# Update phase: the scalar-output contraction transposed into two column halves, with a fold matmul and a reordered Vector step

A Trainium2 kernel in raw Bass, reviewed for correctness before it was run.

## The reference

~~~python
import numpy as np
import jax
import jax.numpy as jnp
def _softmax(x, axis=-1):
    return jax.nn.softmax(x, axis=axis)
def _gelu(x):
    return jax.nn.gelu(x, approximate=True)
def _silu(x):
    return jax.nn.silu(x)
def _sigmoid(x):
    return jax.nn.sigmoid(x)
def _layernorm(x, axis=-1, eps=1e-05):
    m = jnp.mean(x, axis=axis, keepdims=True)
    v = jnp.var(x, axis=axis, keepdims=True)
    return (x - m) / jnp.sqrt(v + eps)
def _scatter_add(tgt, idx, src, axis=0):
    return tgt.at[idx].add(src)
def _segment_sum(src, seg, n):
    return jax.ops.segment_sum(src, seg, n)
kernel_name = 'mk_gnn_preln_d1_gnn_r32_729cb2'
def setup_inputs(seed: int=0):
    np.random.seed(seed)
    _w = jnp.asarray
    def _rec_inputs():
        import jax
        import jax.numpy as jnp
        _gk = jax.random.key(seed)
        x = -1.686e-05 + 1 * jax.random.normal(jax.random.fold_in(_gk, 1), (3125, 160), jnp.float32)
        src = jax.random.randint(jax.random.fold_in(_gk, 2), (50000,), 0, 3125, jnp.int32)
        dst = jnp.minimum((3125 * jax.random.uniform(jax.random.fold_in(_gk, 3), (50000,)) ** 2.0).astype(jnp.int32), 99999)
        _o = jnp.argsort(dst, stable=True)
        src = src[_o]
        dst = dst[_o]
        edge_attr_4 = 0.0007022 + 0.999661 * jax.random.normal(jax.random.fold_in(_gk, 11), (50000, 4), jnp.float32)
        node_vec1 = -0.00915711 + 0.999674 * jax.random.normal(jax.random.fold_in(_gk, 13), (3125, 1), jnp.float32)
        return (x, src, dst, edge_attr_4, node_vec1)
    x, src, dst, edge_attr_4, node_vec1 = _rec_inputs()
    def _L0_gnn_setup():
        import jax, jax.numpy as jnp
        import numpy as np
        MUL0, MUL1 = (64, 32)
        INV_SQRT3 = 1.0 / np.sqrt(3.0)
        def _split(x):
            return (x[:, :MUL0], x[:, MUL0:].reshape(x.shape[0], MUL1, 3))
        def _merge(o0, o1):
            return jnp.concatenate([o0, o1.reshape(o1.shape[0], -1)], axis=-1)
        def _tp(x0, x1, y0, y1, w000, w011, w101, w110):
            fan0 = x0.shape[1] * y0.shape[1] + x1.shape[1] * y1.shape[1]
            fan1 = x0.shape[1] * y1.shape[1] + x1.shape[1] * y0.shape[1]
            out0 = (jnp.einsum('eu,ev,uvw->ew', x0, y0, w000) + INV_SQRT3 * jnp.einsum('euk,evk,uvw->ew', x1, y1, w110)) / np.sqrt(fan0)
            out1 = (jnp.einsum('eu,evk,uvw->ewk', x0, y1, w011) + jnp.einsum('euk,ev,uvw->ewk', x1, y0, w101)) / np.sqrt(fan1)
            return (out0, out1)
        def _lin(x0, x1, w0, w1):
            return (x0 @ w0 / np.sqrt(x0.shape[1]), jnp.einsum('euk,uv->evk', x1, w1) / np.sqrt(x1.shape[1]))
        key = jax.random.key(seed)
        ks = jax.random.split(key, 20)
        N, E = (50000, 15625)
        inp = {'node_features': jax.random.normal(ks[0], (N, MUL0 + 3 * MUL1), dtype=jnp.float32), 'edge_index': jax.random.randint(ks[1], (2, E), 0, N, dtype=jnp.int64), 'edge_attr_tensor': jax.random.normal(ks[2], (E, 4), dtype=jnp.float32), 'node_attr_scalar_raw': jax.random.normal(ks[3], (N, 1), dtype=jnp.float32), 'wm000': jax.random.normal(ks[4], (MUL0, 1, MUL0), dtype=jnp.float32), 'wm011': jax.random.normal(ks[5], (MUL0, 1, MUL1), dtype=jnp.float32), 'wm101': jax.random.normal(ks[6], (MUL1, 1, MUL1), dtype=jnp.float32), 'wm110': jax.random.normal(ks[7], (MUL1, 1, MUL0), dtype=jnp.float32), 'lm0': jax.random.normal(ks[8], (MUL0, MUL0), dtype=jnp.float32), 'lm1': jax.random.normal(ks[9], (MUL1, MUL1), dtype=jnp.float32), 'wu000': jax.random.normal(ks[10], (MUL0, MUL0, MUL0), dtype=jnp.float32), 'wu011': jax.random.normal(ks[11], (MUL0, MUL1, MUL1), dtype=jnp.float32), 'wu101': jax.random.normal(ks[12], (MUL1, MUL0, MUL1), dtype=jnp.float32), 'wu110': jax.random.normal(ks[13], (MUL1, MUL1, MUL0), dtype=jnp.float32), 'lu0': jax.random.normal(ks[14], (MUL0, MUL0), dtype=jnp.float32), 'lu1': jax.random.normal(ks[15], (MUL1, MUL1), dtype=jnp.float32)}
        return inp
    _L0_gnn_all = _L0_gnn_setup()
    _L0_gnn_in = {k: v for k, v in _L0_gnn_all.items() if k in ('wm000', 'wm011', 'wm101', 'wm110', 'lm0', 'lm1', 'wu000', 'wu011', 'wu101', 'wu110', 'lu0', 'lu1')}
    del _L0_gnn_all
    return {'x': x, 'src': src, 'dst': dst, 'edge_attr_4': edge_attr_4, 'node_vec1': node_vec1, 'L0_gnn_wm000': _L0_gnn_in['wm000'], 'L0_gnn_wm011': _L0_gnn_in['wm011'], 'L0_gnn_wm101': _L0_gnn_in['wm101'], 'L0_gnn_wm110': _L0_gnn_in['wm110'], 'L0_gnn_lm0': _L0_gnn_in['lm0'], 'L0_gnn_lm1': _L0_gnn_in['lm1'], 'L0_gnn_wu000': _L0_gnn_in['wu000'], 'L0_gnn_wu011': _L0_gnn_in['wu011'], 'L0_gnn_wu101': _L0_gnn_in['wu101'], 'L0_gnn_wu110': _L0_gnn_in['wu110'], 'L0_gnn_lu0': _L0_gnn_in['lu0'], 'L0_gnn_lu1': _L0_gnn_in['lu1']}
def reference(x, src, dst, edge_attr_4, node_vec1, L0_gnn_wm000, L0_gnn_wm011, L0_gnn_wm101, L0_gnn_wm110, L0_gnn_lm0, L0_gnn_lm1, L0_gnn_wu000, L0_gnn_wu011, L0_gnn_wu101, L0_gnn_wu110, L0_gnn_lu0, L0_gnn_lu1):
    import jax
    import jax.numpy as jnp
    def _L0_gnn_ref(node_features, edge_index, edge_attr_tensor, node_attr_scalar_raw, wm000, wm011, wm101, wm110, lm0, lm1, wu000, wu011, wu101, wu110, lu0, lu1):
        import jax, jax.numpy as jnp
        import numpy as np
        MUL0, MUL1 = (64, 32)
        INV_SQRT3 = 1.0 / np.sqrt(3.0)
        def _split(x):
            return (x[:, :MUL0], x[:, MUL0:].reshape(x.shape[0], MUL1, 3))
        def _merge(o0, o1):
            return jnp.concatenate([o0, o1.reshape(o1.shape[0], -1)], axis=-1)
        def _tp(x0, x1, y0, y1, w000, w011, w101, w110):
            fan0 = x0.shape[1] * y0.shape[1] + x1.shape[1] * y1.shape[1]
            fan1 = x0.shape[1] * y1.shape[1] + x1.shape[1] * y0.shape[1]
            out0 = (jnp.einsum('eu,ev,uvw->ew', x0, y0, w000) + INV_SQRT3 * jnp.einsum('euk,evk,uvw->ew', x1, y1, w110)) / np.sqrt(fan0)
            out1 = (jnp.einsum('eu,evk,uvw->ewk', x0, y1, w011) + jnp.einsum('euk,ev,uvw->ewk', x1, y0, w101)) / np.sqrt(fan1)
            return (out0, out1)
        def _lin(x0, x1, w0, w1):
            return (x0 @ w0 / np.sqrt(x0.shape[1]), jnp.einsum('euk,uv->evk', x1, w1) / np.sqrt(x1.shape[1]))
        N = node_features.shape[0]
        row, col = (edge_index[0], edge_index[1])
        r_vec = edge_attr_tensor[:, :3]
        dist = edge_attr_tensor[:, 3:4]
        e0 = dist
        e1 = r_vec[:, None, :]
        xj0, xj1 = _split(node_features[col])
        m0, m1 = _tp(xj0, xj1, e0, e1, wm000, wm011, wm101, wm110)
        d0, d1 = _lin(xj0, xj1, lm0, lm1)
        msgs = _merge(m0 + d0, m1 + d1)
        agg = jax.ops.segment_sum(msgs, row, num_segments=N)
        a0, a1 = _split(agg)
        x0, x1 = _split(node_features)
        u0, u1 = _tp(x0, x1, a0, a1, wu000, wu011, wu101, wu110)
        ud0, ud1 = _lin(x0, x1, lu0, lu1)
        return node_features + _merge(u0 + ud0, u1 + ud1)
    edge_index = jnp.stack([src, dst])
    h = jnp.maximum(_layernorm(x, axis=-1), 0.0)
    x = x + _L0_gnn_ref(h, edge_index, edge_attr_4, node_vec1, L0_gnn_wm000, L0_gnn_wm011, L0_gnn_wm101, L0_gnn_wm110, L0_gnn_lm0, L0_gnn_lm1, L0_gnn_wu000, L0_gnn_wu011, L0_gnn_wu101, L0_gnn_wu110, L0_gnn_lu0, L0_gnn_lu1)
    return x
_drawn_inputs = setup_inputs
def setup_inputs(seed=0):
    import zlib
    import numpy as np
    out = dict(_drawn_inputs(seed))
    spreads = {}
    factors = {}
    for name, (base, spread) in spreads.items():
        noise = np.random.default_rng([zlib.crc32(name.encode()), seed]).standard_normal(out[name].shape)
        drawn = base * np.exp(spread * noise) if base else spread * noise
        out[name] = jnp.asarray(drawn.astype(out[name].dtype))
    for name, factor in factors.items():
        out[name] = (out[name] * factor).astype(out[name].dtype)
    return out
~~~

## The kernel before

This version passed the check below.

Parts that the change does not touch are left out, as marked.

~~~python
from contextlib import ExitStack
import numpy as np
import concourse.bass as bass
from concourse import mybir
def gnn_layer(nc, x, src, dst, edge_attr, wm000, wm011, wm101, wm110, lm0, lm1,
              wu000, wu011, wu101, wu110, lu0, lu1, out):
    f32, i32 = mybir.dt.float32, mybir.dt.int32
    ALU, ACT, AX = mybir.AluOpType, mybir.ActivationFunctionType, mybir.AxisListType
    N, D = x.shape
    E = src.shape[0]
    M0, M1 = lm0.shape[0], lm1.shape[0]
    V = 3 * M1
    P = 128
    NB = 25
    B = N // NB
    assert B * NB == N and B <= P and M0 + V == D
    EC = -(-E // P)
    TAIL = E - (P - 1) * EC
    assert 0 < TAIL <= EC
    SC = 17
    NSC = EC // SC
    assert NSC * SC == EC
    REC = 6
    GT = 2
    GE = GT * P
    NG = (E - NB) // GE + NB
    NSLOT = 8
    NPART = 4
    AHEAD = 3
    NT = NG * GT
    DUMP = P * NT
    NPAD = P * EC - E
    GH, GD, GR, GV = 0, D, 2 * D, 2 * D + 3 * M0
    GW = GV + M1
    HALF = GW // 2
    NCH = -(-GW // P)
    GREST = GW - (NCH - 1) * P
    MAGIC = 12582912.0
    FAN_M = M0 + M1
# ... lines 40 to 44 left out
    NC = C0 + C1
    TQ = 4
    HC = 16
    VA = M0 - 2 * HC
    NTC = NC - HC
    NQ = NTC // TQ
    assert 2 * M0 == P and NQ * TQ == NTC
    h_dram = nc.dram_tensor("h_dram", (N, D), f32, kind="Internal").ap()
    t011_dram = nc.dram_tensor("t011_dram", (NB, B, M1 * M1), f32, kind="Internal").ap()
    h0t_dram = nc.dram_tensor("h0t_dram", (NB, M0, B), f32, kind="Internal").ap()
    rec_dram = nc.dram_tensor("rec_dram", (P * NT + NPAD, REC), f32, kind="Internal").ap()
    ctx = ExitStack()
    with ctx:
        def sb(name, shape, dt=f32):
            return ctx.enter_context(nc.sbuf_tensor(name, shape, dt))
        def sem(name):
            return ctx.enter_context(nc.semaphore(name))
        hx_sb = sb("hx_sb", [B, NB, D])
        G = sb("G", [P, NB, 2, HALF])
# ... lines 64 to 77 left out
        EARLY = 3 * SC
        HB = (NB + 1) // 2
        assert (NB + 1) * EARLY <= HB * EC
        ZB = -(-NT * REC // GW)
        early = ExitStack()
        def eb(name, shape, dt=f32):
            return early.enter_context(nc.sbuf_tensor(name, shape, dt))
# ... lines 85 to 109 left out
        big = early.enter_context(nc.sbuf_tensor("one_hot_blocks", [P, NB + 1, EC], f32))
        scan = early.enter_context(nc.sbuf_tensor("running_places", [P, HB, EC], f32))
        tst = scan[0:B, :, :].rearrange("p b t -> p (b t)")[:, 0:M1 * M1]
        cps_bank = early.enter_context(nc.psum_tensor("count_prefix", [P, 512], f32))
        cps = cps_bank[:, 0:2 * (NB + 1)].rearrange("p (i b) -> p i b", i=2)
        psH = early.enter_context(nc.psum_tensor("psH", [P, 512], f32))
        psL = early.enter_context(nc.psum_tensor("psL", [P, 512], f32))
        psT0 = early.enter_context(nc.psum_tensor("psT0", [P, 2, 512], f32))
        with early, nc.Block() as block:
            @block.sync
            def _(sp):
# ... lines 121 to 128 left out
                sp.dma_start(ea[P - 1:P, 0:TAIL, :], edge_attr[(P - 1) * EC:E, :].rearrange("(p t) c -> p t c", p=1)
                             ).then_inc(s["attrs_loaded"], 16)
                sp.dma_start(hx_sb[:, :, :], x.rearrange("(b p) f -> p b f", p=B)).then_inc(s["nodes_loaded"], 16)
                sp.wait_ge(s["consts_made"], 1)
                sp.dma_start(rec_dram[0:P * NT, :].rearrange("(p t) c -> p (t c)", p=P),
# ... lines 134 to 154 left out
                for i in range(2):
                    sp.dma_start(W0[i * M0:(i + 1) * M0, 0:HC, :],
                                 wu000[i * HC:(i + 1) * HC].rearrange("u v w -> v u w")).then_inc(wl, 16)
                sp.dma_start(W0[:, HC:C0, :],
                             wu000[2 * HC:M0].rearrange("u v w -> (u v) w").rearrange("(c p) w -> p c w", p=P)
# ... lines 160 to 180 left out
            def _(pool):
# ... lines 182 to 187 left out
                pool.memset(lower[:, :], 0.0).then_inc(s["consts_made"], 1)
                pool.memset(ident[:, :], 0.0).then_inc(s["consts_made"], 1)
                pool.wait_ge(s["consts_made"], 4)
                pool.affine_select(out=lower[:, :], in_=lower[:, :], compare_op=ALU.is_ge, fill=1.0,
# ... lines 192 to 194 left out
                pool.iota(gidx[:, :], pattern=[[1, NG]], base=0, channel_multiplier=0,
                          allow_small_or_imprecise_dtypes=True).then_inc(s["consts_made"], 1)
                pool.wait_ge(s["consts_made"], 7)
                pool.memset(Wm[:, :, :], 0.0).then_inc(s["weights_zeroed"], 1)
                pool.memset(L1[:, :], 0.0).then_inc(s["weights_zeroed"], 1)
                pool.memset(G[:, ZB:NB, :, :], 0.0).then_inc(s["G_zeroed"], 1)
                pool.wait_ge(s["zero_sent"], 16)
                def step(t, slot):
                    pool.wait_ge(s[f"staged{slot}"], 4 * (t // 2 + 1))
                    for j in range(SC):
# ... lines 205 to 219 left out
            def _(act):
                act.wait_ge(s["attrs_loaded"], 32)
                act.wait_ge(s["edges_loaded"], 64)
                act.wait_ge(s["rows_ready"], 1)
                def step(c0, slot, value):
                    act.wait_ge(s[f"scattered{slot}"], value) if value is not None else None
                    cols = bass.ds(c0, SC)
                    act.activation(stage_row[:, slot, :], row_f[:, cols], ACT.Copy).then_inc(s[f"staged{slot}"], 1)
                    act.activation(stage[:, slot, :, 0], local[:, cols], ACT.Copy).then_inc(s[f"staged{slot}"], 1)
                    act.activation(stage[:, slot, :, 1].bitcast(i32), dst_i[:, cols], ACT.Copy
                                   ).then_inc(s[f"staged{slot}"], 1)
                    act.activation(stage[:, slot, :, 2:6], ea[:, cols, :], ACT.Copy).then_inc(s[f"staged{slot}"], 1)
                step(0, 0, None)
                step(SC, 1, None)
# ... lines 234 to 241 left out
                def scaled(ap, c):
                    n_scaled[0] += 1
                    act.activation(ap, ap, ACT.Copy, scale=float(c)).then_inc(ws, 1)
                def scaled_rows(r0, n, c0, w, c):
                    done = 0
# ... lines 247 to 270 left out
            def _(pe):
                pe.wait_ge(s["consts_made"], 7)
                pe.wait_ge(s["counts_ready"], 1)
                pe.matmul(cps[:, 0, :], lower[:, :], cnt[:, :], start=True, stop=True)
                pe.matmul(cps[:, 1, :], ones[:, :], cnt[:, :], start=True, stop=True).then_inc(s["prefix_ready"], 1)
                pe.wait_ge(s["weights_scaled"], n_scaled[0])
                idn = ident[0:B, 0:B]
                with pe.Fori(0, NB) as b:
# ... lines 279 to 283 left out
                    for i in range(2):
                        last = pe.matmul(psT0[0:B, i, :], h0T[:, :],
                                         W011[:, i * 16:(i + 1) * 16, :].rearrange("p v w -> p (v w)"),
                                         start=True, stop=True)
                    last.then_inc(hp["T011_ready"], 1)
                    pe.wait_ge(hp["linear_added"], 2 * b + 2)
                    pe.matmul(psL[0:B, M0:D], h1T[:, :], L1[:, :], start=True, stop=True)
# ... lines 291 to 293 left out
            def _(dve):
# ... lines 295 to 358 left out
                def each(a):
                    return a.unsqueeze(2).broadcast_to([B, NB, D])
                link(dve.tensor_reduce(mv[:, 0, :], xv, AX.X, ALU.add))
                link(dve.tensor_scalar(mv[:, 0, :], mv[:, 0, :], 1.0 / D, None, ALU.mult))
# ... lines 363 to 372 left out
                dve.tensor_copy(h_sb[:, :, M0:D].rearrange("p b (k u) -> p b u k", k=3),
                                xc[:, :, M0:D].rearrange("p b (u k) -> p b u k", k=3)).then_inc(s["h_ready"], 1)
                link(dve.tensor_tensor(hx_sb[:, :, :], xv, xc, ALU.add))
                gview = big[:, :, :].rearrange("p b t -> p (b t)")[:, 0:NB * NG].rearrange("p (b g) -> p g b", b=NB)
                link(dve.tensor_tensor(gview, gidx[:, :].unsqueeze(2).broadcast_to([P, NG, NB]),
# ... lines 378 to 382 left out
                dve.wait_ge(s["h_ready"], 2)
                with dve.Fori(0, NB) as b:
                    at = bass.ds(b, 1)
                    dve.tensor_copy(hst[:, None, :], h_sb[:, at, :]).then_inc(hp["h_staged"], 1)
                    dve.wait_ge(hp["h_transposed"], b + 1)
                    dve.wait_ge(hp["h0T_stored"], b * 16 + 16)
# ... lines 389 to 393 left out
                    dve.wait_ge(hp["linear_ready"], b + 1)
                    dve.tensor_tensor(hx_sb[:, at, 0:M0], hx_sb[:, at, 0:M0], psL[0:B, None, 0:M0], ALU.add
                                      ).then_inc(hp["linear_added"], 1)
                    hx1 = hx_sb[:, at, M0:D].rearrange("p b (u k) -> p b u k", k=3)
                    dve.tensor_tensor(hx1, hx1, psL[0:B, None, M0:D].rearrange("p b (k u) -> p b u k", k=3), ALU.add
                                      ).then_inc(hp["linear_added"], 1)
        sums = ExitStack()
        rec = sums.enter_context(nc.sbuf_tensor("rec", [P, NSLOT, GT, REC], f32))
        Z = sums.enter_context(nc.sbuf_tensor("Z", [P, NSLOT, GT, GW], f32))
        O = sums.enter_context(nc.sbuf_tensor("O", [P, NSLOT, GT, B], f32))
        rv = sums.enter_context(nc.sbuf_tensor("rv", [P, 2, GT, 3, M1], f32))
        nodes = sums.enter_context(nc.sbuf_tensor("node_numbers", [P, B], f32))
        gp = sums.enter_context(nc.psum_tensor("G_part", [P, NPART, 2, 512], f32))
# ... lines 407 to 411 left out
        LOOPS, LEFT = divmod(NG, NSLOT)
        assert LEFT >= AHEAD and NSLOT % NPART == 0
        rec_rows = rec_dram[0:P * NT, :].rearrange("(p t) c -> p t c", p=P)
        def groups(eng, body):
            with eng.Fori(0, LOOPS) as i:
                for slot in range(NSLOT):
                    body(i * NSLOT + slot, i, slot)
            for slot in range(LEFT):
                body(LOOPS * NSLOT + slot, LOOPS, slot)
        with sums, nc.Block() as block:
            @block.sync
            def _(sp):
                def load(g, turn, slot):
                    sp.wait_ge(q["G_part_ready"], g + 1)
                    sp.dma_start(rec[:, slot, :, :], rec_rows[:, bass.ds(g * GT, GT), :]).then_inc(rec_in[slot], 16)
                groups(sp, load)
            @block.gpsimd
            def _(pool):
                pool.iota(nodes[:, :], pattern=[[1, B]], base=1, channel_multiplier=0,
                          allow_small_or_imprecise_dtypes=True).then_inc(q["numbers_made"], 1)
                def gather(g, turn, slot):
                    pool.wait_ge(q["G_part_ready"], g + 1)
                    pool.wait_ge(rec_in[slot], turn * 16 + 16)
                    pool.sem_inc(q["gathers_begun"], 1)
                    for j in range(GT):
# ... lines 437 to 442 left out
            def _(act):
                def scale_rows(g, turn, slot):
                    act.wait_ge(gathered[slot], turn * (16 * GT) + 16 * GT)
                    for j in range(GT):
                        act.activation(Z[:, slot, j, GD:GD + D], Z[:, slot, j, GH:GH + D], ACT.Copy,
                                       scale=rec[:, slot, j, 5:6]).then_inc(q["edge_products"], 1)
                        for k in range(1, 3):
                            lo = GR + k * M0
                            act.activation(Z[:, slot, j, lo:lo + M0], Z[:, slot, j, GH:GH + M0], ACT.Copy,
                                           scale=rec[:, slot, j, 2 + k:3 + k]).then_inc(q["edge_products"], 1)
                groups(act, scale_rows)
            @block.tensor
            def _(pe):
                pe.sem_inc(q["G_part_ready"], NSLOT)
                def product(g, turn, slot):
                    pe.wait_ge(q["products"], 3 * g + 3)
                    pe.wait_ge(q["edge_products"], 3 * GT * g + 3 * GT)
                    pe.wait_ge(q["G_added"], g + 1)
                    for j in range(GT):
                        for i in range(2):
                            last = pe.matmul(gp[0:B, slot % NPART, i, 0:HALF], O[:, slot, j, :],
                                             Z[:, slot, j, i * HALF:(i + 1) * HALF], start=j == 0, stop=j == GT - 1)
                    last.then_inc(q["G_part_ready"], 1)
                groups(pe, product)
            @block.vector
            def _(dve):
                dve.sem_inc(q["G_added"], NPART)
                dve.wait_ge(q["numbers_made"], 1)
                def add(g, slot, at):
                    dve.wait_ge(q["G_part_ready"], g + 1 + NSLOT)
                    dve.wait_ge(q["G_added"], g + NPART)
                    dve.tensor_tensor(G[0:B, bass.ds(at, 1), :, :], G[0:B, bass.ds(at, 1), :, :],
                                      gp[0:B, slot % NPART:slot % NPART + 1, :, 0:HALF], ALU.add).then_inc(q["G_added"], 1)
                def products(g, turn, slot):
                    c = rec[:, slot, :, :]
                    zs = Z[:, slot, :, :]
                    h = slot % 2
                    dve.wait_ge(rec_in[slot], turn * 16 + 16)
                    dve.wait_ge(q["G_part_ready"], g + 1)
                    dve.tensor_tensor(O[:, slot, :, :], nodes[:, None, :].broadcast_to([P, GT, B]),
                                      c[:, :, 0:1].broadcast_to([P, GT, B]), ALU.is_equal).then_inc(q["products"], 1)
                    dve.wait_ge(gathered[slot], turn * (16 * GT) + 16 * GT)
                    dve.tensor_tensor(rv[:, h, :, :, :], zs[:, :, M0:D].rearrange("p j (k u) -> p j k u", k=3),
                                      c[:, :, 2:5].unsqueeze(3).broadcast_to([P, GT, 3, M1]), ALU.mult
# ... lines 487 to 492 left out
                def block_numbers(g0, n):
                    return nc.values_load_multi_w_load_instructions(
                        gblk_i[0:1, bass.ds(g0, n)], engines=[mybir.EngineType.DVE], min_val=0, max_val=NB - 1)[1]
                for g in range(AHEAD):
                    products(g, 0, g)
                with dve.Fori(0, LOOPS) as i:
                    at = block_numbers(i * NSLOT, NSLOT)
                    for slot in range(NSLOT):
                        g = i * NSLOT + slot
                        products(g + AHEAD, i + (slot + AHEAD) // NSLOT, (slot + AHEAD) % NSLOT)
                        add(g, slot, at[slot])
                at = block_numbers(LOOPS * NSLOT, LEFT)
                for slot in range(LEFT):
                    if slot + AHEAD < LEFT:
                        products(LOOPS * NSLOT + slot + AHEAD, LOOPS, slot + AHEAD)
                    add(LOOPS * NSLOT + slot, slot, at[slot])
        up = ExitStack()
        def ub(name, shape):
            return up.enter_context(nc.sbuf_tensor(name, shape, f32))
        Gs = ub("Gs", [B, 2, GW])
        hs = ub("hs", [B, 2, D])
        GT_ = ub("GT", [P, 2, NCH, B])
        a_sb = ub("agg", [B, 2, D])
        a00 = ub("a00", [B, 2, 2, M0])
        a0T = ub("a0T", [P, 2, B])
        hb = ub("hb", [P, HC, B])
        pairsT = ub("pairsT", [P, 2, HC, B])
        t011 = ub("t011", [B, 2, M1, M1])
        pairs = ub("pairs", [B, 2, NTC * P])
        q3 = ub("q3", [B, 3, M1 * M1])
        PT = ub("PT", [P, 2, TQ, B])
        prod = ub("prod", [B, 3, 2, M1, M1])
        vsum = ub("vsum", [B, 2, 3, M1])
        res = ub("res", [B, 2, D])
        psA = up.enter_context(nc.psum_tensor("psA", [P, 2, 512], f32))
        psO = up.enter_context(nc.psum_tensor("psO", [P, 2, 512], f32))
        psT = up.enter_context(nc.psum_tensor("psT", [P, 2, 512], f32))
        psP = up.enter_context(nc.psum_tensor("psP", [P, 2, 512], f32))
        u = {n: sem(n) for n in (
            "block_staged", "preparing", "prepared", "T101_ready", "T101_used", "products_by_vector",
            "products_by_pool", "vsum_ready", "pairs_by_vector", "pairs_by_pool", "pairs_by_scalar", "pool_step",
            "chunks_transposed", "chunks_copied", "chunks_summed", "res_ready", "res_stored",
            "hb_in", "loads_begun")}
        NPREP = 5
        out_v = out.rearrange("(b p) f -> p b f", p=B)
        PREP_AT = (0, 1, 2)
        T_AT = 3
        KP = 2
        stored = [sem("stored0"), sem("stored1")]
        t011_in = [sem("t011_in0"), sem("t011_in1")]
        hs_in = [sem("hs_in0"), sem("hs_in1")]
        def pipelined(eng, step):
            loops = (NB - 2) // 2
            with eng.Fori(0, loops) as i:
                for slot in range(2):
                    step(i * 2 + slot, slot, i * 2 + slot + 1)
            for b in range(2 * loops, NB):
                step(b, b % 2, b + 1 if b + 1 < NB else None)
        def pairs_free(b):
            return 1 if isinstance(b, int) and b == 0 else b * NQ - NQ + 2
        def vectors(a, slot):
            return a[:, slot, M0:D].rearrange("p (k u) -> p k u", k=3)
        with up, nc.Block() as block:
            @block.scalar
            def _(act):
                act.sem_inc(u["chunks_copied"], 2)
                act.sem_inc(u["prepared"], 1)
                def stage(b, slot):
                    act.activation(Gs[:, slot, :], G[0:B, bass.ds(b, 1), :, :].rearrange("p b i f -> p (b i f)"),
                                   ACT.Copy).then_inc(u["block_staged"], 1)
                def prepare(b, slot, part):
                    act.wait_ge(u["preparing"], 3 * b + 1 + part)
                    def copy(dst, of):
                        act.activation(dst, of, ACT.Copy).then_inc(u["prepared"], 1)
                    if part == 0:
                        copy(GT_[:, slot, 0:4, :], psA[:, 0, 0:4 * B].rearrange("p (c n) -> p c n", c=4))
                        copy(GT_[0:GREST, slot, 4, :], psA[0:GREST, 1, 0:B])
                    elif part == 1:
                        copy(a_sb[:, slot, :], psA[0:B, 0, 0:D])
                        copy(a00[:, slot, :, :], psA[0:B, 0, None, 0:M0].broadcast_to([B, 2, M0]))
                    else:
                        copy(a0T[:, slot, :], psA[:, 1, 0:B])
                def pair(b, slot, r):
                    row = 2 * HC + r
                    act.activation(pairs[:, slot, r * M0:(r + 1) * M0], a_sb[:, slot, 0:M0], ACT.Copy,
                                   scale=hs[:, slot, row:row + 1]).then_inc(u["pairs_by_scalar"], 1)
                def all_pairs(b, slot, rows):
                    act.wait_ge(u["prepared"], NPREP * b + 4)
                    act.wait_ge(hs_in[slot], (b - slot) * 8 + 16)
                    for r in rows:
                        pair(b, slot, r)
                def step(b, slot, nxt):
                    for c in range(NQ):
                        act.wait_ge(u["chunks_transposed"], b * NQ + c + 1)
                        act.wait_ge(u["chunks_summed"], b * NQ + c + 1)
                        act.activation(PT[:, c % 2, :, :], psP[:, c % 2, 0:TQ * B].rearrange("p (c n) -> p c n", c=TQ),
                                       ACT.Copy).then_inc(u["chunks_copied"], 1)
                        if nxt is not None:
                            if c in PREP_AT:
                                prepare(nxt, 1 - slot, PREP_AT.index(c))
                            if c > 0:
                                all_pairs(nxt, 1 - slot, range(VA * (c - 1) // (NQ - 1), VA * c // (NQ - 1)))
                    if not isinstance(b, int) or b + 2 < NB:
                        stage(b + 2, slot)
                stage(0, 0)
                for part in range(3):
                    prepare(0, 0, part)
                all_pairs(0, 0, range(VA))
                stage(1, 1)
                pipelined(act, step)
            @block.tensor
            def _(pe):
                pe.sem_inc(u["chunks_summed"], 2)
                idn = ident[0:B, 0:B]
                def prepare(b, slot, part):
                    if part == 0:
                        pe.wait_ge(u["block_staged"], b + 1)
                        pe.wait_ge(u["prepared"], NPREP * b + 1)
                        for c in range(4):
                            pe.transpose(psA[:, 0, c * B:(c + 1) * B], Gs[:, slot, c * P:(c + 1) * P], idn)
                        last = pe.transpose(psA[0:GREST, 1, 0:B], Gs[:, slot, 4 * P:GW], idn)
                    elif part == 1:
                        pe.wait_ge(u["prepared"], NPREP * b + 3)
                        for c in range(NCH):
                            k = P if c < NCH - 1 else GREST
                            last = pe.matmul(psA[0:B, 0, 0:D], GT_[0:k, slot, c, :], Wm[0:k, c, :],
                                             start=c == 0, stop=c == NCH - 1)
                    else:
                        pe.wait_ge(u["prepared"], NPREP * b + 5)
                        last = pe.transpose(psA[:, 1, 0:B], a00[:, slot, :, :].rearrange("p i v -> p (i v)"), idn)
                    last.then_inc(u["preparing"], 1)
                def first_products(b, slot):
                    pe.wait_ge(u["T101_used"], b + 1)
                    pe.wait_ge(u["prepared"], NPREP * b + 6)
                    for i in range(2):
                        last = pe.matmul(psT[0:B, i, :], a0T[0:M0, slot, :],
                                         W101[:, i * 16:(i + 1) * 16, :].rearrange("p u w -> p (u w)"),
                                         start=True, stop=True)
                    last.then_inc(u["T101_ready"], 1)
                def step(b, slot, nxt):
                    pe.wait_ge(u["pairs_by_vector"], b + 1)
                    pe.wait_ge(u["pairs_by_scalar"], VA * b + VA)
                    pe.wait_ge(u["pairs_by_pool"], b + 2)
                    pe.wait_ge(u["res_ready"], 2 * b + 1)
                    for c in range(NQ + 1):
                        if c < NQ:
                            pe.wait_ge(u["chunks_copied"], b * NQ + c + 1)
                            for m in range(TQ):
                                ch = c * TQ + m
                                last = pe.transpose(psP[:, c % 2, m * B:(m + 1) * B],
                                                    pairs[:, slot, ch * P:(ch + 1) * P], idn)
                            last.then_inc(u["chunks_transposed"], 1)
                        if nxt is not None and c in PREP_AT:
                            prepare(nxt, 1 - slot, PREP_AT.index(c))
                        if nxt is not None and c == T_AT:
                            first_products(nxt, 1 - slot)
                        for ch in range(HC * c // (NQ + 1), HC * (c + 1) // (NQ + 1)):
                            pe.matmul(psO[0:B, slot, 0:M0], pairsT[:, slot, ch, :], W0[:, ch, :],
                                      start=ch == 0, stop=False)
                        if c > 0:
                            pe.wait_ge(u["chunks_copied"], b * NQ + c + 2)
                            for m in range(TQ):
                                ch = (c - 1) * TQ + m
                                last = pe.matmul(psO[0:B, slot, 0:M0], PT[:, (c - 1) % 2, m, :], W0[:, HC + ch, :],
                                                 start=False, stop=ch == NTC - 1)
                            last.then_inc(u["chunks_summed"], 1)
                for part in range(3):
                    prepare(0, 0, part)
                first_products(0, 0)
                pipelined(pe, step)
            @block.gpsimd
            def _(pool):
                pool.sem_inc(u["pairs_by_pool"], 1)
                def make_pairs(b, slot):
                    pool.wait_ge(u["prepared"], NPREP * b + 4)
                    pool.wait_ge(hs_in[slot], (b - slot) * 8 + 16)
                    pool.wait_ge(u["chunks_summed"], pairs_free(b))
                    pool.wait_ge(u["pairs_by_pool"], b + 1)
                    a, h = a_sb[:, slot, :], hs[:, slot, :]
                    for k in range(3):
                        lo = M0 + k * M1
                        pool.tensor_tensor(q3[:, k, :].rearrange("p (u v) -> p u v", v=M1),
                                           h[:, lo:lo + M1].unsqueeze(2).broadcast_to([B, M1, M1]),
                                           a[:, None, lo:lo + M1].broadcast_to([B, M1, M1]), ALU.mult
                                           ).then_inc(u["pool_step"], 1)
                    pool.wait_ge(u["pool_step"], 4 * b + 3)
                    pool.tensor_tensor(q3[:, 0, :], q3[:, 0, :], q3[:, 1, :], ALU.add).then_inc(u["pool_step"], 1)
                    pool.wait_ge(u["pool_step"], 4 * b + 4)
                    pool.tensor_tensor(pairs[:, slot, VA * M0:NTC * P], q3[:, 0, :], q3[:, 2, :], ALU.add
                                       ).then_inc(u["pairs_by_pool"], 1)
                def products(b, slot):
                    pool.wait_ge(t011_in[slot], (b - slot) * 8 + 16)
                    pool.wait_ge(u["vsum_ready"], b + 1)
                    pool.tensor_tensor(prod[:, 0:KP, 0, :, :], t011[:, slot, None, :, :].broadcast_to([B, KP, M1, M1]),
                                       vectors(a_sb, slot)[:, 0:KP, :].unsqueeze(3).broadcast_to([B, KP, M1, M1]),
                                       ALU.mult).then_inc(u["products_by_pool"], 1)
                def step(b, slot, nxt):
                    products(b, slot)
                    if nxt is not None:
                        make_pairs(nxt, 1 - slot)
                make_pairs(0, 0)
                pipelined(pool, step)
            @block.vector
            def _(dve):
# ... lines 697 to 699 left out
                def make_pairs(b, slot):
                    dve.wait_ge(u["prepared"], NPREP * b + 6)
                    dve.wait_ge(u["hb_in"], b * 32 + 32)
                    dve.wait_ge(u["chunks_summed"], pairs_free(b))
                    dve.tensor_tensor(pairsT[:, slot, :, :], hb[:, :, :], a0T[:, slot, None, :].broadcast_to([P, HC, B]),
                                      ALU.mult).then_inc(u["pairs_by_vector"], 1)
                def second_products(b, slot):
                    dve.wait_ge(u["T101_ready"], b + 1)
                    dve.wait_ge(hs_in[slot], (b - slot) * 8 + 16)
                    dve.wait_ge(u["vsum_ready"], b + 1)
                    dve.tensor_tensor(
                        prod[:, :, 1, :, :],
                        psT[0:B, :, :].rearrange("p i (c w) -> p (i c) w", w=M1)[:, None, :, :].broadcast_to([B, 3, M1, M1]),
                        vectors(hs, slot).unsqueeze(3).broadcast_to([B, 3, M1, M1]), ALU.mult
                    ).then_inc(u["T101_used"], 1)
                    dve.wait_ge(t011_in[slot], (b - slot) * 8 + 16)
                    dve.tensor_tensor(prod[:, KP:3, 0, :, :], t011[:, slot, None, :, :].broadcast_to([B, 3 - KP, M1, M1]),
                                      vectors(a_sb, slot)[:, KP:3, :].unsqueeze(3).broadcast_to([B, 3 - KP, M1, M1]),
                                      ALU.mult).then_inc(u["products_by_vector"], 1)
                def vector_sums(b, slot):
                    dve.wait_ge(u["T101_used"], b + 2)
                    dve.wait_ge(u["products_by_vector"], b + 1)
                    dve.wait_ge(u["products_by_pool"], b + 1)
                    dve.tensor_reduce(vsum[:, slot, :, :], prod[:, :, :, :, :].rearrange("p k i c w -> p k w (i c)"),
                                      AX.X, ALU.add).then_inc(u["vsum_ready"], 1)
                def finish(b, slot):
                    at = bass.ds(b, 1)
                    dve.wait_ge(u["chunks_summed"], b * NQ + NQ + 2)
                    dve.wait_ge(u["res_stored"], b + 1)
                    dve.wait_ge(u["vsum_ready"], b + 2)
                    dve.tensor_tensor(res[:, slot, None, 0:M0], psO[0:B, slot, None, 0:M0], hx_sb[:, at, 0:M0], ALU.add
                                      ).then_inc(u["res_ready"], 1)
                    dve.tensor_tensor(res[:, slot, None, M0:D].rearrange("p b (u k) -> p b u k", k=3),
                                      vsum[:, slot, :, :].rearrange("p k u -> p u k")[:, None, :, :],
                                      hx_sb[:, at, M0:D].rearrange("p b (u k) -> p b u k", k=3), ALU.add
                                      ).then_inc(u["res_ready"], 1)
                def step(b, slot):
                    second_products(b, slot)
                    if not isinstance(b, int) or b > 0:
                        finish(b - 1, 1 - slot)
                    vector_sums(b, slot)
                    if not isinstance(b, int) or b + 1 < NB:
                        make_pairs(b + 1, 1 - slot)
                make_pairs(0, 0)
                step(0, 0)
                loops = (NB - 2) // 2
                with dve.Fori(0, loops) as i:
                    for n in range(2):
                        step(i * 2 + n + 1, 1 - n)
                for b in range(2 * loops + 1, NB):
                    step(b, b % 2)
                finish(NB - 1, (NB - 1) % 2)
            @block.sync
            def _(sp):
                sp.sem_inc(u["res_stored"], 2)
                def load_hb(b):
                    for i in range(2):
                        rows = h0t_dram[bass.ds(b, 1), i * HC:(i + 1) * HC, :].rearrange("b u n -> b (u n)")
                        sp.dma_start(hb[i * M0:(i + 1) * M0, :, :].rearrange("p u n -> p (u n)")[:, None, :],
                                     rows[None, :, :].broadcast_to([M0, 1, HC * B])).then_inc(u["hb_in"], 16)
                def load(b, slot):
                    sp.dma_start(hs[:, slot, None, :], h_dram.rearrange("(b p) f -> p b f", p=B)[:, bass.ds(b, 1), :]
                                 ).then_inc(hs_in[slot], 16)
                    sp.dma_start(t011[:, slot, :, :].rearrange("p v w -> p (v w)")[:, None, :],
                                 t011_dram[bass.ds(b, 1), :, :].rearrange("b p f -> p b f")
                                 ).then_inc(t011_in[slot], 16)
                def step(b, slot, nxt):
                    if not isinstance(b, int) or b + 2 < NB:
                        sp.wait_ge(u["pairs_by_vector"], b + 2)
                        sp.sem_inc(u["loads_begun"], 1)
                        load_hb(b + 2)
                        sp.wait_ge(u["pairs_by_scalar"], b * VA + VA)
                        sp.sem_inc(u["loads_begun"], 1)
                        sp.wait_ge(u["pairs_by_pool"], b + 2)
                        sp.sem_inc(u["loads_begun"], 1)
                        sp.wait_ge(u["T101_used"], b + 2)
                        sp.sem_inc(u["loads_begun"], 1)
                        sp.wait_ge(u["products_by_pool"], b + 1)
                        sp.wait_ge(u["products_by_vector"], b + 1)
                        sp.sem_inc(u["loads_begun"], 1)
                        load(b + 2, slot)
                    sp.wait_ge(u["res_ready"], 2 * b + 6)
                    sp.dma_start(out_v[:, bass.ds(b, 1), :], res[:, slot, None, :]).then_inc(stored[slot], 16)
                    sp.wait_ge(stored[slot], (b - slot) * 8 + 16)
                    sp.sem_inc(u["res_stored"], 1)
# ... lines 785 to 788 left out
                load_hb(1)
                pipelined(sp, step)
                sp.wait_ge(stored[0], 16 * ((NB + 1) // 2))
                sp.wait_ge(stored[1], 16 * (NB // 2))
_INS = ["x", "src", "dst", "edge_attr_4"] + ["L0_gnn_" + n for n in (
    "wm000", "wm011", "wm101", "wm110", "lm0", "lm1", "wu000", "wu011", "wu101", "wu110", "lu0", "lu1")]
def kernel(**inputs):
    import concourse.bacc as _bacc
    from concourse.bass_utils import run_bass_kernel_spmd as _run
    nc = _bacc.Bacc("TRN2", target_bir_lowering=False, num_devices=1)
    arrays, args = {}, []
    for name in _INS:
        a = np.ascontiguousarray(inputs[name])
        arrays[f"in_{name}"] = a
        args.append(nc.dram_tensor(f"in_{name}", a.shape, mybir.dt.from_np(a.dtype), kind="ExternalInput").ap())
    shape = arrays["in_x"].shape
    args.append(nc.dram_tensor("out", shape, mybir.dt.float32, kind="ExternalOutput").ap())
    gnn_layer(nc, *args)
    r = _run(nc, [arrays], core_ids=[0])
    return r.results[0]["out"]
~~~

## The change

The 40 accumulating products of each node block are turned around. The 64-column weight chunk becomes the stationary operand, and successive chunks alternate between PSUM partitions 0-63 and 64-127, so that both column halves of the array are used. ScalarE copies the two transposed half sums to SBUF, and one matmul against two stacked identities adds them and turns them back to node-major form. That fold is issued inside the next block's step. VectorE computes its vector sums before it finishes the previous block, so that it need not wait on the fold so early.

~~~diff
--- before.py
+++ after.py
@@ -520,8 +520,10 @@
         t011 = ub("t011", [B, 2, M1, M1])
         pairs = ub("pairs", [B, 2, NTC * P])
         q3 = ub("q3", [B, 3, M1 * M1])
         PT = ub("PT", [P, 2, TQ, B])
+        sumT = ub("sumT", [P, 2, B])
+        fold = ub("fold", [P, M0])
         prod = ub("prod", [B, 3, 2, M1, M1])
         vsum = ub("vsum", [B, 2, 3, M1])
         res = ub("res", [B, 2, D])
         psA = up.enter_context(nc.psum_tensor("psA", [P, 2, 512], f32))
@@ -531,9 +533,9 @@
         u = {n: sem(n) for n in (
             "block_staged", "preparing", "prepared", "T101_ready", "T101_used", "products_by_vector",
             "products_by_pool", "vsum_ready", "pairs_by_vector", "pairs_by_pool", "pairs_by_scalar", "pool_step",
             "chunks_transposed", "chunks_copied", "chunks_summed", "res_ready", "res_stored",
-            "hb_in", "loads_begun")}
+            "hb_in", "loads_begun", "fold_made", "sums_copied", "out0_ready")}
         NPREP = 5
         out_v = out.rearrange("(b p) f -> p b f", p=B)
         PREP_AT = (0, 1, 2)
         T_AT = 3
@@ -547,8 +549,16 @@
                 for slot in range(2):
                     step(i * 2 + slot, slot, i * 2 + slot + 1)
             for b in range(2 * loops, NB):
                 step(b, b % 2, b + 1 if b + 1 < NB else None)
+        def from_second(eng, step):
+            step(0, 0)
+            loops = (NB - 2) // 2
+            with eng.Fori(0, loops) as i:
+                for n in range(2):
+                    step(i * 2 + n + 1, 1 - n)
+            for b in range(2 * loops + 1, NB):
+                step(b, b % 2)
         def pairs_free(b):
             return 1 if isinstance(b, int) and b == 0 else b * NQ - NQ + 2
         def vectors(a, slot):
             return a[:, slot, M0:D].rearrange("p (k u) -> p k u", k=3)
@@ -593,8 +603,13 @@
                             if c > 0:
                                 all_pairs(nxt, 1 - slot, range(VA * (c - 1) // (NQ - 1), VA * c // (NQ - 1)))
                     if not isinstance(b, int) or b + 2 < NB:
                         stage(b + 2, slot)
+                    act.wait_ge(u["chunks_summed"], b * NQ + NQ + 2)
+                    act.activation(sumT[:, slot, :], psO[:, slot, 0:B], ACT.Copy).then_inc(u["sums_copied"], 1)
+                for i in range(2):
+                    half = slice(i * M0, (i + 1) * M0)
+                    act.activation(fold[half, :], ident[half, half], ACT.Copy).then_inc(u["fold_made"], 1)
                 stage(0, 0)
                 for part in range(3):
                     prepare(0, 0, part)
                 all_pairs(0, 0, range(VA))
@@ -628,13 +643,24 @@
                         last = pe.matmul(psT[0:B, i, :], a0T[0:M0, slot, :],
                                          W101[:, i * 16:(i + 1) * 16, :].rearrange("p u w -> p (u w)"),
                                          start=True, stop=True)
                     last.then_inc(u["T101_ready"], 1)
-                def step(b, slot, nxt):
+                def fold_sums(b, slot):
+                    pe.wait_ge(u["sums_copied"], b + 1)
+                    pe.matmul(psO[0:B, slot, P:P + M0], sumT[:, slot, :], fold[:, :], start=True, stop=True
+                              ).then_inc(u["out0_ready"], 1)
+                def step(b, slot):
+                    nxt = b + 1 if not isinstance(b, int) or b + 1 < NB else None
                     pe.wait_ge(u["pairs_by_vector"], b + 1)
                     pe.wait_ge(u["pairs_by_scalar"], VA * b + VA)
                     pe.wait_ge(u["pairs_by_pool"], b + 2)
                     pe.wait_ge(u["res_ready"], 2 * b + 1)
+                    chunks = iter(range(NC))
+                    def sum_chunk(pairs_T, ch):
+                        turn = next(chunks)
+                        half = slice(turn % 2 * M0, (turn % 2 + 1) * M0)
+                        return pe.matmul(psO[half, slot, 0:B], W0[:, ch, :], pairs_T,
+                                         start=turn < 2, stop=turn >= NC - 2)
                     for c in range(NQ + 1):
                         if c < NQ:
                             pe.wait_ge(u["chunks_copied"], b * NQ + c + 1)
                             for m in range(TQ):
@@ -646,21 +672,22 @@
                             prepare(nxt, 1 - slot, PREP_AT.index(c))
                         if nxt is not None and c == T_AT:
                             first_products(nxt, 1 - slot)
                         for ch in range(HC * c // (NQ + 1), HC * (c + 1) // (NQ + 1)):
-                            pe.matmul(psO[0:B, slot, 0:M0], pairsT[:, slot, ch, :], W0[:, ch, :],
-                                      start=ch == 0, stop=False)
+                            sum_chunk(pairsT[:, slot, ch, :], ch)
+                        if c == 1 and (not isinstance(b, int) or b > 0):
+                            fold_sums(b - 1, 1 - slot)
                         if c > 0:
                             pe.wait_ge(u["chunks_copied"], b * NQ + c + 2)
                             for m in range(TQ):
-                                ch = (c - 1) * TQ + m
-                                last = pe.matmul(psO[0:B, slot, 0:M0], PT[:, (c - 1) % 2, m, :], W0[:, HC + ch, :],
-                                                 start=False, stop=ch == NTC - 1)
+                                last = sum_chunk(PT[:, (c - 1) % 2, m, :], HC + (c - 1) * TQ + m)
                             last.then_inc(u["chunks_summed"], 1)
                 for part in range(3):
                     prepare(0, 0, part)
                 first_products(0, 0)
-                pipelined(pe, step)
+                pe.wait_ge(u["fold_made"], 2)
+                from_second(pe, step)
+                fold_sums(NB - 1, (NB - 1) % 2)
             @block.gpsimd
             def _(pool):
                 pool.sem_inc(u["pairs_by_pool"], 1)
                 def make_pairs(b, slot):
@@ -723,32 +750,26 @@
                     dve.tensor_reduce(vsum[:, slot, :, :], prod[:, :, :, :, :].rearrange("p k i c w -> p k w (i c)"),
                                       AX.X, ALU.add).then_inc(u["vsum_ready"], 1)
                 def finish(b, slot):
                     at = bass.ds(b, 1)
-                    dve.wait_ge(u["chunks_summed"], b * NQ + NQ + 2)
+                    dve.wait_ge(u["out0_ready"], b + 1)
                     dve.wait_ge(u["res_stored"], b + 1)
                     dve.wait_ge(u["vsum_ready"], b + 2)
-                    dve.tensor_tensor(res[:, slot, None, 0:M0], psO[0:B, slot, None, 0:M0], hx_sb[:, at, 0:M0], ALU.add
+                    dve.tensor_tensor(res[:, slot, None, 0:M0], psO[0:B, slot, None, P:P + M0], hx_sb[:, at, 0:M0], ALU.add
                                       ).then_inc(u["res_ready"], 1)
                     dve.tensor_tensor(res[:, slot, None, M0:D].rearrange("p b (u k) -> p b u k", k=3),
                                       vsum[:, slot, :, :].rearrange("p k u -> p u k")[:, None, :, :],
                                       hx_sb[:, at, M0:D].rearrange("p b (u k) -> p b u k", k=3), ALU.add
                                       ).then_inc(u["res_ready"], 1)
                 def step(b, slot):
                     second_products(b, slot)
+                    vector_sums(b, slot)
                     if not isinstance(b, int) or b > 0:
                         finish(b - 1, 1 - slot)
-                    vector_sums(b, slot)
                     if not isinstance(b, int) or b + 1 < NB:
                         make_pairs(b + 1, 1 - slot)
                 make_pairs(0, 0)
-                step(0, 0)
-                loops = (NB - 2) // 2
-                with dve.Fori(0, loops) as i:
-                    for n in range(2):
-                        step(i * 2 + n + 1, 1 - n)
-                for b in range(2 * loops + 1, NB):
-                    step(b, b % 2)
+                from_second(dve, step)
                 finish(NB - 1, (NB - 1) % 2)
             @block.sync
             def _(sp):
                 sp.sem_inc(u["res_stored"], 2)
~~~

## The check

The check is the build for the chip, then a run in the instruction-level simulator with its race detector on. The run must end, and the outputs must be finite and agree with the reference within bounds. The ways it can end:

A. it passes
B. a data race: two accesses to the same memory (SBUF, PSUM or DRAM) that nothing orders, a PSUM bank conflict among them
C. a semaphore race: a wait that different increments can meet, or an increment or clear that is not ordered with a wait and can change what the wait sees
D. deadlock or hang: instructions wait on each other for ever, whether the build finds the cycle, the simulator stops, or the run times out
E. NaN or inf turns up in an output or on the way
F. wrong values: finite, but they differ from the reference by more than the check allows
G. a read of memory that was never written or still holds another tile's data, or an access out of bounds
H. the build refuses the kernel: no space, an operand or instruction that the hardware rules do not allow, or a check of the builder such as low-precision accumulation
I. the chip stops the program with an error

## The review, before the run

**Accumulation in psO (least trusted).**
- Each slot of `psO` is one 2 KiB bank, and two groups are now open in it at once.
- Turns 0 and 1 both carry `start=turn < 2`. Turn 0 writes partitions 0-63 and turn 1 writes 64-127.
- The Trainium skill's PSUM page says a starting matmul clears written bits for its bank over only the 32-partition quadrants it writes. Turn 1 therefore leaves the first half's bits set, and turn 2 accumulates.
- If the clear covered the whole bank, chunk 0 would be lost.
- The turn count is 16 `pairsT` chunks (2,2,2,3,2,2,3 over c = 0..6) plus 6·4 `PT` chunks, which is 40 = NC. Turns 38 and 39 stop the two halves.
- The output starts at partition 64 with 64 columns, which is a legal column tile. The shapes are lhsT [128,64], rhs [128,125], out [64,125].

**Fold.**
- `sumT` [128,125] and `fold` [128,64] give out[n,w] = sumT[w,n] + sumT[w+64,n], which is right.
- All 128 partitions of `psO[:, slot, 0:B]` are written before the copy.
- Both halves of `fold` are written on their own partitions from the identity's diagonal blocks, and PE waits for `fold_made` 2.
- The fold's `start=True` clears bits in the bank of block b-1, whose sums ScalarE has already copied. Step b's open groups are in the other bank.

**Who orders psO.**
- PE to ScalarE: the copy waits `chunks_summed` ≥ 6b+8. That is the initial 2 plus 6(b+1), so every sum of block b is done.
- ScalarE to PE: `fold_sums(b)` waits `sums_copied` ≥ b+1 before writing columns 128-191 of that bank.
- PE to VectorE: `finish(b)` waits `out0_ready` ≥ b+1.
- VectorE to PE: step b+2 waits `res_ready` ≥ 2b+5. SP's wait of 2b+6 for a finished block implies a start value of 4, so 2b+5 is the psO-reading add of `finish(b)`.
- No two engines can meet in one bank.

**sumT reuse.** ScalarE rewrites slot s in step b after all of PE's step b. `fold_sums(b-2)` was issued in step b-1, so it is done.

**Vector reorder.**
- `vector_sums(b)` overwrites `vsum[slot]`, last read by `finish(b-2)`.
- It waits `products_by_vector` ≥ b+1, raised by `second_products(b)`, which follows `finish(b-2)` in the queue.
- `finish(b-1)` reads the other slot and waits `vsum_ready` ≥ b+1, which is the initial 1 plus b sums.
- `prod` is still guarded by `vsum_ready`, and `res` by `res_stored`.

**Deadlock.**
- PE step b stops at c == 1 for `sums_copied` ≥ b, raised at the end of ScalarE step b-1. That needs PE step b-1 and, earlier in the same ScalarE step, the `hs` load of block b.
- Before c == 1, PE needs `chunks_copied` ≥ 6b+2, already met by step b-1. It also needs `block_staged` ≥ b+2; `stage(b+1)` precedes the new wait in ScalarE's program.
- The part-1 preparation needs ScalarE's part 0 in step b, which comes before any pairs wait.
- ScalarE's closing wait needs PE's c = 3 `first_products`, so `T101_used` ≥ b+2 from `second_products(b)`. That comes ahead of `finish(b-1)` in the Vector step.
- `vector_sums(b)` needs Pool's `products(b)`, whose `t011` load was issued in SP step b-2.
- SP holds up loads for b+2 until block b-1 is stored, but nothing before that fold uses them. No cycle closes.

**Loop trips.** `from_second` runs 0, then 11·2 blocks (1..22), then 23 and 24. `nxt` is None only for 24. There are 24 folds in steps and one after the loop, against 25 `sums_copied` and 25 `finish` calls.

**Space.** PSUM is unchanged at 8 banks. SBUF gains 1000 + 256 bytes per partition. The visible update buffers come to about 114 KB, and the persistent ones to roughly 94 KB by estimate, against about 212,800 usable. It is tight but seems to fit.

**Numerics.** Everything stays fp32, and the fold adds one identity product. `ident` was built in an earlier block. Its declaration is not shown; the `0:B` slices suggest it is 128 wide.

Chances: A 86%, B 3%, C 1%, D 2%, E 1%, F 3%, G 1%, H 3%, I 0%.

Forecast: A.

## The result

The version passed the check.

## Which parts matter

Each of these was run through the same check:

- the change without its part at lines 650 to 657 (from `pe.matmul(psO[0:B, slot, 0:M0], pairsT[:, slot, ch, :], W0[:, ch, :],`) of the kernel before: read memory that it had not written, or went out of bounds ("RuntimeError: Attempt to read data for psum tensor psO (id: 7) accessed memory that's potentially conflicting with /   - G_part (line 406, ")

## Why

**What the run with a part left out shows.** Lines 650 to 657 hold both old matmuls, and this part of the change also inserts the in-step `fold_sums(b - 1, 1 - slot)`. Without it, the chunk sums go back to `psO[0:B, slot, 0:M0]`: partitions 0-124, columns 0-63. The new ScalarE copy still reads `psO[:, slot, 0:B]`: partitions 0-127, columns 0-124. Columns 64-124 and the last three partitions then hold whatever the bank held before.

That run ended in a read of `psO` "potentially conflicting with" `G_part`, the PSUM tensor of the earlier phase. The printed message names no instruction. The ScalarE copy is the likely reader, because VectorE would still be waiting on `out0_ready`. In the full version the two halves, each [64, 125], cover every byte that is copied.

**Two open groups in one bank.** `start=turn < 2` starts partitions 0-63 on turn 0 and partitions 64-127 on turn 1. The PSUM page of the Trainium skill says a starting matmul clears bits only over the quadrants it writes, so turn 1 leaves turn 0's bits alone. The `pairsT` chunks come as 2, 2, 2, 3, 2, 2, 3 and the `PT` chunks as 6·4, which makes 40 turns. `stop=turn >= NC - 2` therefore ends both halves. With `turn < 1` the upper half would have no start: in blocks 0 and 1 it could add onto what the earlier phase left in the bank, while later blocks would find bits that the fold's start had cleared (not run).

**PE to ScalarE.** `chunks_summed` begins at 2 and gains 6 per block, the last on turn 39. The wait for `b * NQ + NQ + 2` is met only when all sums of block b are done. One less would let the copy read the bank while PE still writes it (not run).

**ScalarE to PE to VectorE and back.**
- The fold waits for `sums_copied` ≥ b + 1.
- `finish` waits for `out0_ready` ≥ b + 1.
- Step b on PE waits for `res_ready` ≥ 2b + 1. The initial value is not printed, but SP's wait for 2b + 6 implies 4. The wait therefore means the first add of `finish(b - 2)`, the last reader of that bank.

**No cycle.** In Vector's code order, `make_pairs(b)` ends step b-1 and `finish(b - 1)` stands in step b. `finish(b - 1)` waits for the fold at c == 1 of PE step b. That PE step needs `pairs_by_vector` ≥ b + 1, already raised by `make_pairs(b)`. The fold also needs ScalarE's copy at the end of its step b-1, which waits for PE step b-1 and, earlier in the same ScalarE step, for the `hs` load of block b; neither stands behind `finish(b - 1)`.

Had Vector run `finish(b)` ahead of `make_pairs(b + 1)` within step b, it would wait for a fold in PE step b+1. That PE step would wait for the pairs behind it on Vector, and both would stop for ever (not run).

**The reorder.** `vector_sums(b)` writes `vsum[:, slot]`, whose last reader is `finish(b - 2)` in the step before. `finish(b - 1)` reads the other slot.

**The fold's arithmetic.** `fold` stacks two identity blocks, so the matmul gives sumT[w, n] + sumT[w + 64, n] in node order, in fp32.

**What is not settled.** No single wait, the Vector reorder or the start flags were run alone. That each is needed, or that the reorder is worth its place, rests on reading. Several initial semaphore values and the full SBUF total stand in lines left out. Only the passing build shows that everything fits.

## On a chip

The simulator pass leaves open how a chip treats the two interleaved column halves in one PSUM bank. The PSUM page of the Trainium skill supports it: written bits cleared per quadrant as measured on trn2, and AWS's statement that different column tiles may access one bank on disjoint partitions. Nothing shown is a run on a chip or a timing.

## The review in hindsight

The forecast of a pass was right. The deciding step was the `psO` one: the review saw two groups open in one bank, noted that "Turn 1 therefore leaves the first half's bits set", and counted all 40 turns against the start and stop flags.

It then closed the ring from PE to ScalarE to PE to VectorE with numbers, and followed the delayed fold through each engine's program order for a cycle. Its line "All 128 partitions of `psO[:, slot, 0:B]` are written before the copy" is the very condition that the run without the matmul part breaks.

The SBUF total was an estimate over partly hidden buffers and was marked as one. The start value of `res_ready` was likewise inferred from SP's wait, and the review says so. No real flaw shows.

## What to carry to other kernels

When a matmul's output is transposed or split over partition halves, compare the exact rectangle that the next engine reads with the rectangle that the matmuls write; reusing a bank from an earlier phase turns any gap into a read of stale data. For two groups open in one bank, each with its own starting matmul, check that they lie in different 32-partition quadrants.
